# A change to a kernel

A Trainium2 kernel in raw Bass. Each change is traced through the code before it is run; then its result is given, and at the end why.

## The inputs

The reference program's inputs, by name, type and shape:

~~~text
L0_attn_x: float32 [8, 512, 128]
L0_attn_time_decay: float32 [128]
L0_attn_time_first: float32 [128]
L0_attn_W_tm: float32 [128, 384]
L0_attn_g1: float32 [128]
L0_attn_b1: float32 [128]
L0_attn_tmk: float32 [1, 1, 128]
L0_attn_tmv: float32 [1, 1, 128]
L0_attn_tmr: float32 [1, 1, 128]
L0_attn_W_cm: float32 [128, 512]
L0_attn_W_cp: float32 [512, 128]
L0_attn_g2: float32 [128]
L0_attn_b2: float32 [128]
L0_attn_cmk: float32 [1, 1, 128]
L0_attn_cmr: float32 [1, 1, 128]
L0_ffn_Wr: float32 [128, 8]
L0_ffn_br: float32 [8]
L0_ffn_W_up: float32 [4, 128, 341]
L0_ffn_b_up: float32 [4, 341]
L0_ffn_W_down: float32 [8, 341, 128]
L0_ffn_b_down: float32 [8, 128]
~~~

## The kernel

This version passes the check below. Parts that the changes do not touch are left out, as marked.

~~~python
from contextlib import ExitStack
import concourse.bass as bass
from concourse import mybir
ALU = mybir.AluOpType
ACT = mybir.ActivationFunctionType
F32 = mybir.dt.float32
F16 = mybir.dt.float16
BF16 = mybir.dt.bfloat16
I32 = mybir.dt.int32
U32 = mybir.dt.uint32
AX = mybir.AxisListType
PARAMS = ["time_decay", "time_first", "g1", "b1", "tmk", "tmv", "tmr", "g2", "b2", "cmk", "cmr"]
MIXES = ["tmk", "tmv", "tmr", "cmk"]
def rwkv_plus_expert_choice(nc, x, chan_cols, chan_rows, W_tm, W_cm, W_cp, Wr, br, W_up, b_up_t, W_down, b_down, out):
    B, T, C = x.shape
    E = Wr.shape[1]
    NGRP, _, F = W_up.shape
    EG = E // NGRP
    P = 128
    assert C == P and T == 4 * P and E == B and EG == 2
    Q = T // P
    NTOK = B * T
    NF = B * Q
    KTOP = NTOK // E
    NG = KTOP // P
    FJ = [min(P, F - P * j) for j in range((F + P - 1) // P)]
    NJ = W_cm.shape[1] // C
    TP = T + 2
    ROW = C + E
    PAIRS = B // 2
    LN_EPS, WKV_EPS, NEG_INF = 1e-5, 1e-8, -1e38
    LO, HI = 32, KTOP // 32
    TINY = 2.0 ** -126
    EXP_STEPS = (64, 32, 16, 8, 4, 2, 1)
    MAN_BITS = 23
    TURN_STEPS = 7
    assert len(EXP_STEPS) == 7 and 1 + TURN_STEPS * (PAIRS - 1) + 1 == MAN_BITS
    CH = P // E
    W = NTOK // CH
    xn_rows = nc.dram_tensor("xn_rows", [NTOK, ROW], F32, kind="Internal").ap()
    y_base = nc.dram_tensor("y_base", [NTOK, C], F32, kind="Internal").ap()
# ... lines 42 to 44 left out
    rows_v = xn_rows.rearrange("(f p) c -> p f c", p=P)
    ctx = ExitStack()
    with ctx:
        def sb(name, shape, dt=F32):
            return ctx.enter_context(nc.sbuf_tensor(name, shape, dt))
        def pb(name, shape, dt=F32):
            return ctx.enter_context(nc.psum_tensor(name, shape, dt))
        def sem(name):
            return ctx.enter_context(nc.semaphore(name))
        xtok = sb("xtok", [P, B, T])
        htok = sb("htok", [P, B, T])
        xT = sb("xT", [P, B, TP])
        kd = sb("kd", [P, B, T])
        st = sb("st", [P, B, TP])
        vb = sb("vb", [P, B, T])
        rb = sb("rb", [P, B, T])
        ca = sb("ca", [P, B, T])
        cb = sb("cb", [P, B, T])
        rel = vb[:, :, :].rearrange("p (s j) t -> p s j t", s=2)
        par = sb("par", [P, len(PARAMS)])
        om = sb("om", [P, len(PARAMS)])
        col = {n: par[:, i:i + 1] for i, n in enumerate(PARAMS)}
        omc = {n: om[:, i:i + 1] for i, n in enumerate(PARAMS)}
        wrow = sb("wrow", [P, T])
        mixrow = sb("mixrow", [P, len(MIXES), C])
# ... lines 70 to 78 left out
        same = sb("same", [P, P], BF16)
# ... lines 80 to 82 left out
        mv = sb("mv", [P, NF, 2])
        rs = sb("rs", [P, 2, NF])
        nt = sb("nt", [P, 2, NF])
        va = sb("va", [P, 2, NF])
        nb = sb("nb", [P, NF])
        prob = sb("prob", [P, NF, E])
        pcl = sb("pcl", [P, 2, E, CH])
        rmax = sb("rmax", [P, NF])
        pE = sb("pE", [P, W])
        hit = sb("hit", [P, W], BF16)
        cand = sb("cand", [P, 1])
        delta = sb("delta", [P, MAN_BITS])
        pw = sb("pw", [P, MAN_BITS])
        ok = sb("ok", [P, 1])
        cnt = sb("cnt", [P, 1], BF16)
        gtc = sb("gtc", [P, 1], BF16)
# ... lines 99 to 130 left out
        cps = small[:, NF * E:NF * E + 1]
# ... lines 132 to 135 left out
        kvr_ps = [(mm[0], mm[1], mv_ps), (moe[0], moe[1], tp[1])]
        kk_ps = [mm[0], mm[1], small]
        x_loaded = [sem(f"x_loaded{b}") for b in range(B)]
# ... lines 139 to 143 left out
        dve_step = sem("dve_step")
        act_step = sem("act_step")
        weights_ready = sem("weights_ready")
        rs_ready = sem("rs_ready")
        xn_ready = sem("xn_ready")
        h_ready = sem("h_ready")
        rows_stored = sem("rows_stored")
        xT_psum = sem("xT_psum")
        hT_psum = sem("hT_psum")
        xT_ready = sem("xT_ready")
        hT_ready = sem("hT_ready")
        logits_psum = sem("logits_psum")
        k_psum = sem("k_psum")
        v_psum = sem("v_psum")
        r_psum = sem("r_psum")
        k_ready = sem("k_ready")
        v_ready = sem("v_ready")
        r_ready = sem("r_ready")
        m_ready = sem("m_ready")
        ab_ready = sem("ab_ready")
        abexp_ready = sem("abexp_ready")
        s_ready = sem("s_ready")
        lns_ready = sem("lns_ready")
        e_ready = sem("e_ready")
# ... lines 168 to 171 left out
        xp_ready = sem("xp_ready")
# ... lines 173 to 178 left out
        cnt_ready = sem("cnt_ready")
        count_psum = sem("count_psum")
# ... lines 181 to 220 left out
            late.append((wdn[0:fj, :, j, :], W_down[:, P * j:P * j + fj, :].rearrange("e f c -> f e c")))
        late.append((wdn[FJ[-1]:FJ[-1] + 1, :, len(FJ) - 1, :], b_down.rearrange("(o e) c -> o e c", o=1)))
        N_LOADS, N_LATE = 16 * len(loads), 16 * len(late)
        parts = [(0, 1), (2, 3), tuple(range(4, B))]
        rs_part = {b: n + 1 for n, mine in enumerate(parts) for b in mine}
        ORDER = [("ln", 0), ("ln", 1), ("ln", 2), ("ln", 3), ("eexp", 0), ("eexp", 1), ("eexp", 2), ("eexp", 3),
                 ("gates", 0), ("gates", 1), ("gates", 2), ("gates", 3),
# ... lines 228 to 237 left out
            for b in (2 * n, 2 * n + 1) if kind in ("x1tok", "xn2T") else (n,) if kind == "x2tok" else ():
                tp_turn[kind, b] = len(tp_turn)
        def position(b):
            return (0 if b < 2 else len(EXP_STEPS) + 1 + TURN_STEPS * (b // 2 - 1)) + 4 * (b % 2)
        block = ctx.enter_context(nc.Block())
        @block.sync
        def _(sp):
            def tiles(t, b):
                return t[:, b, :].rearrange("p (q c) -> p q c", q=Q)
            for b in range(B):
                sp.dma_start(tiles(xtok, b), x_v[b, :, :, :]).then_inc(x_loaded[b], 16)
            with nc.allow_non_contiguous_dma(reason="a few hundred bias values"):
                for dst, src in late:
                    sp.dma_start(dst, src).then_inc(late_loaded, 16)
            sp.dma_start(y_base.rearrange("(a n) c -> a (n c)", a=16),
                         x.rearrange("b (h t) c -> (b h) (t c)", h=2)).then_inc(base_copied, 16)
            with sp.Fori(0, PAIRS) as i:
                sp.wait_ge(xn_ready, i + 1)
                sp.dma_start(rows_v[:, bass.ts(i, 2 * Q), 0:C],
                             htok[:, bass.ts(i, 2), :].rearrange("p b (q c) -> p (b q) c", q=Q)).then_inc(rows_stored, 16)
            sp.wait_ge(prob_ready, 1)
            sp.dma_start(rows_v[:, :, C:ROW], prob[:, :, :]).then_inc(rows_stored, 16)
            sp.wait_ge(yo_added, E)
            for s in range(2):
                sp.dma_start(tiles(xtok, s), base_v[s, :, :, :]).then_inc(base_loaded[s], 16)
            with sp.Fori(1, PAIRS) as i:
                for s in range(2):
                    sp.wait_ge(base_loaded[s], i * 16)
                    sp.dma_start(tiles(xtok, i * 2 + s), base_v[i * 2 + s, :, :, :]).then_inc(base_loaded[s], 16)
            with sp.Fori(0, B) as b:
                sp.wait_ge(res_ready, b + 1)
                sp.dma_start(out_v[b, :, :, :], tiles(xtok, b)).then_inc(out_stored, 16)
            sp.wait_ge(out_stored, 16 * B)
            sp.wait_ge(rows_stored, 16 * (PAIRS + 1))
        @block.gpsimd
        def _(pool):
            n = [0]
            def link(ins):
                n[0] += 1
                ins.then_inc(pool_step, 1)
                pool.wait_ge(pool_step, n[0])
            g = nc.gpsimd
            g.memset(st[:, :, 0:1], NEG_INF)
            g.memset(weps[:, :], WKV_EPS)
            g.memset(wrow[:, :], 1.0)
            g.memset(onesw[:, :], 1.0)
            for j in range(MAN_BITS):
                g.memset(pw[:, j:j + 1], 2.0 ** -(j + 1))
            g.memset(same[:, :], 1.0)
            link(g.memset(ident[:, :], 0.0))
            by_e = same[:, :].rearrange("k (e c) -> k e c", e=E)
# ... lines 289 to 295 left out
                   base=-(NTOK // 2), channel_multiplier=1, allow_small_or_imprecise_dtypes=True)
            g.affine_select(out=ident[:, :], in_=ident[:, :], compare_op=ALU.not_equal, fill=1.0, base=0,
                            pattern=[[-1, P]], channel_multiplier=1).then_inc(consts_ready, 1)
            pool.wait_ge(w_loaded, N_LOADS)
            g.tensor_scalar(om[:, :], par[:, :], -1.0, 1.0, ALU.mult, ALU.add)
            g.tensor_scalar(wrow[:, :], wrow[:, :], col["time_decay"], None, ALU.mult)
            g.tensor_tensor(wtm[:, :], wtm[:, :], mixrow[:, 0:3, :].rearrange("p n c -> p (n c)"), ALU.mult)
            link(g.tensor_tensor(wcm[:, :].rearrange("p (j c) -> p j c", j=NJ), wcm[:, :].rearrange("p (j c) -> p j c", j=NJ),
                                 mixrow[:, 3:4, :].broadcast_to([P, NJ, C]), ALU.mult))
            pool.sem_inc(weights_ready, 1)
            pool.wait_ge(rows_stored, 16 * (PAIRS + 1))
            pool.wait_ge(base_copied, 16)
            pool.wait_ge(idx_ready, 1)
            def gather(e):
                for k in range(NG):
                    g.indirect_dma_start(out=gath[:, e, k, :], out_offset=None, in_=xn_rows[:, :],
                                         in_offset=bass.IndirectOffsetOnAxis(ap=idx[:, e * NG + k:e * NG + k + 1], axis=0),
                                         ).then_inc(gathered[e], 16)
            def scatter(e):
                s = e % 2
                pool.wait_ge(yo_ready, e + 1)
                for k in range(NG):
                    g.indirect_dma_start(out=y_base[:, :],
                                         out_offset=bass.IndirectOffsetOnAxis(ap=idx[:, e * NG + k:e * NG + k + 1], axis=0),
                                         in_=yo[:, s, k, :], in_offset=None, compute_op=ALU.add).then_inc(scattered[s], 16)
            def landed(e):
                pool.wait_ge(scattered[e % 2], 16 * NG * (e // 2 + 1))
                pool.sem_inc(yo_added, 1)
# ... lines 324 to 337 left out
        def _(act):
# ... lines 339 to 342 left out
            for b in range(B):
                act.wait_ge(xT_psum, b + 1)
                a.copy(xT[:, b, 1:T + 1], tp[b % 2][:, :]).then_inc(xT_ready, 1)
                act.wait_ge(rs_ready, rs_part[b])
                act.wait_ge(x_loaded[b], 16)
                for q in range(Q):
                    f = b * Q + q
                    last = a.activation(vb[:, b, P * q:P * q + P], xtok[:, b, P * q:P * q + P], ACT.Identity,
                                        bias=nb[:, f:f + 1], scale=rs[:, 1, f:f + 1])
                last.then_inc(h_ready, 1)
            act.wait_ge(lmax_ready, 1)
            a.activation(prob[:, :, :], prob[:, :, :], ACT.Exp).then_inc(lexp_ready, 1)
            act.wait_ge(w_loaded, N_LOADS)
            def h_channel_major(b):
                act.wait_ge(hT_psum, b + 1)
                a.activation(ca[:, b, :], tp[b == 1][:, :], ACT.Identity, bias=col["b1"], scale=col["g1"]).then_inc(hT_ready, 1)
            def abexp(i):
                act.wait_ge(ab_ready, i + 1)
                a.activation(ca[:, 2 * i:2 * i + 2, :], ca[:, 2 * i:2 * i + 2, :], ACT.Exp, scale=-1.0)
                a.activation(cb[:, 2 * i:2 * i + 2, :], cb[:, 2 * i:2 * i + 2, :], ACT.Exp).then_inc(abexp_ready, 1)
            h_channel_major(0)
            h_channel_major(1)
            h_channel_major(2)
            h_channel_major(3)
            for i in range(PAIRS):
                abexp(i)
                if i < PAIRS - 2:
                    h_channel_major(2 * i + 4)
                    h_channel_major(2 * i + 5)
            def ln(i):
                act.wait_ge(s_ready, 2 * i + 2)
                a.activation(st[:, 2 * i:2 * i + 2, 0:T], st[:, 2 * i:2 * i + 2, 0:T], ACT.Ln,
                             bias=weps[:, 0:1]).then_inc(lns_ready, 1)
            def eexp(i):
                act.wait_ge(e_ready, i + 1)
                a.activation(ca[:, 2 * i:2 * i + 2, :], ca[:, 2 * i:2 * i + 2, :], ACT.Exp, scale=-1.0)
                a.activation(cb[:, 2 * i:2 * i + 2, :], cb[:, 2 * i:2 * i + 2, :], ACT.Exp).then_inc(eexp_ready, 1)
            def gates(i):
                act.wait_ge(e_ready, i + 1)
                a.activation(kd[:, 2 * i:2 * i + 2, :], kd[:, 2 * i:2 * i + 2, :], ACT.Sigmoid, bias=col["time_first"])
                a.activation(rb[:, 2 * i:2 * i + 2, :], rb[:, 2 * i:2 * i + 2, :], ACT.Sigmoid).then_inc(gates_ready, 1)
            def expert(e):
                s = e % 2
                act.wait_ge(gT_psum, e + 1)
                a.copy(xg[:, s, :], moe[s][:, :]).then_inc(xg_ready, 1)
                if e == 0:
                    act.wait_ge(mid_ones, 1)
                    act.wait_ge(late_loaded, N_LATE)
                for j, fj in enumerate(FJ):
                    act.wait_ge(up_psum, e * len(FJ) + (j + 1))
                    a.activation(mid[0:fj, s, j, :], moe[(s + 1 + j) % 2][0:fj, :], ACT.Silu,
                                 bias=bup[0:fj, e // EG, j:j + 1]).then_inc(mid_ready, 1)
                act.wait_ge(down_psum, e + 1)
                if e >= 2:
                    act.wait_ge(yo_added, e - 1)
                for k in range(NG):
                    last = a.activation(yo[:, s, k, :], moe[s][:, C * k:C * k + C], ACT.Copy,
                                        scale=gath[:, e, k, C + e:C + e + 1])
                last.then_inc(yo_ready, 1)
            def x1tok(i):
                for b in (2 * i, 2 * i + 1):
                    n = tp_turn["x1tok", b]
                    act.wait_ge(tp_filled, n + 1)
                    a.copy(ca[:, b, :], tp[n % 2][:, :]).then_inc(tp_copied, 1)
            def xn2T(i):
                for b in (2 * i, 2 * i + 1):
                    n = tp_turn["xn2T", b]
                    act.wait_ge(tp_filled, n + 1)
                    a.activation(rb[:, b, :], tp[n % 2][:, :], ACT.Identity, bias=col["b2"], scale=col["g2"])\
                        .then_inc(tp_copied, 1)
            def rr(i):
                act.wait_ge(z_ready, i + 1)
                a.activation(cb[:, 2 * i:2 * i + 2, :], cb[:, 2 * i:2 * i + 2, :], ACT.Sigmoid).then_inc(rr_ready, 1)
# ... lines 416 to 422 left out
            def x2tok(b):
                n = tp_turn["x2tok", b]
                act.wait_ge(tp_filled, n + 1)
                a.copy(ca[:, b, :], tp[n % 2][:, :]).then_inc(tp_copied, 1)
# ... lines 427 to 430 left out
        def _(dve):
# ... lines 432 to 434 left out
            def link(ins):
                per[0] += 1
                ins.then_inc(dve_step, 1)
                dve.wait_ge(dve_step, per[1] + (steps[0] + per[0]))
            def turn(i, size):
                steps[0] += per[0] if not isinstance(per[1], int) or per[1] == 0 else 0
                per[0], per[1] = 0, i * size
            def turned(size, turns):
                assert per[0] == size, (per[0], size)
                steps[0] += size * turns
                per[0], per[1] = 0, 0
            def statistics(t, b):
                for q in range(Q):
                    last = v.bn_stats(stats[:, b * Q + q, :], t[:, b, P * q:P * q + P])
                return last
            def aggregate(b):
                for q in range(Q):
                    last = v.bn_aggr(mv[:, b * Q + q, :], stats[:, b * Q + q, :])
                return last
            def rsqrt(k, part):
                y, t, u = rs[:, 0:k, part], nt[:, 0:k, part], va[:, 0:k, part]
                link(v.tensor_scalar(t.bitcast(I32), u.bitcast(I32), 1, None, ALU.arith_shift_right))
                link(v.tensor_scalar(y.bitcast(I32), t.bitcast(I32), -1.0, float(0x5F3759DF), ALU.mult, ALU.add))
                for _ in range(3):
                    link(v.tensor_tensor(t, y, y, ALU.mult))
                    link(v.tensor_tensor(t, t, u, ALU.mult))
                    link(v.tensor_scalar(t, t, -0.5, 1.5, ALU.mult, ALU.add))
                    link(v.tensor_tensor(y, y, t, ALU.mult))
            def normalise(dst, src, b, k):
                for q in range(Q):
                    f = b * Q + q
                    last = v.tensor_scalar(dst[:, b, P * q:P * q + P], src[:, b, P * q:P * q + P], mv[:, f, 0:1],
                                           rs[:, k, f:f + 1], ALU.subtract, ALU.mult)
                return last
            for mine in parts:
                for b in mine:
                    dve.wait_ge(x_loaded[b], 16)
                    last = statistics(xtok, b)
                link(last)
                for b in mine:
                    last = aggregate(b)
                link(last)
                part = slice(mine[0] * Q, (mine[-1] + 1) * Q)
                v.tensor_scalar(va[:, 0, part], mv[:, part, 1], LN_EPS, None, ALU.add)
                link(v.tensor_scalar(va[:, 1, part], mv[:, part, 1], 1.0 + LN_EPS, LN_EPS * LN_EPS, ALU.mult, ALU.add))
                rsqrt(2, part)
                v.scalar_tensor_tensor(nb[:, part], mv[:, part, 0], -1.0, rs[:, 1, part], ALU.mult, ALU.mult)\
                    .then_inc(rs_ready, 1)
                for b in mine:
                    last = normalise(htok, xtok, b, 0)
                    if b % 2:
                        last.then_inc(xn_ready, 1)
            def mix(dst, b, name, psum, psum_sem, ready, first=0):
                dve.wait_ge(psum_sem, b + (1 + first))
                v.scalar_tensor_tensor(dst[:, b, :], xT[:, b, 0:T], omc[name], psum[:, :],
                                       ALU.mult, ALU.add).then_inc(ready, 1)
            def coefficients(i, ready):
                d = kd[:, bass.ts(i, 2), :]
                v.tensor_scalar(ca[:, bass.ts(i, 2), :], d, col["time_decay"], 0.0, ALU.subtract, ALU.max)
                v.tensor_scalar(cb[:, bass.ts(i, 2), :], d, col["time_decay"], 0.0, ALU.subtract, ALU.min)\
                    .then_inc(ready, 1)
            dve.wait_ge(logits_psum, B)
            dve.wait_ge(w_loaded, N_LOADS)
# ... lines 498 to 501 left out
            dve.wait_ge(xT_ready, B)
            v.tensor_copy(xT[:, :, 0:1], xT[:, :, 1:2]).then_inc(xp_ready, 1)
            dve.wait_ge(lexp_ready, 1)
            link(v.tensor_reduce(rmax[:, :], prob[:, :, :], AX.X, ALU.add))
            link(v.reciprocal(rmax[:, :], rmax[:, :]))
            v.tensor_tensor(prob[:, :, :], prob[:, :, :], rmax[:, :].unsqueeze(2).broadcast_to([P, NF, E]), ALU.mult)\
                .then_inc(prob_ready, 1)
            dve.wait_ge(prob_ready, 1)
            for h in range(2):
                last = v.tensor_scalar(pcl[:, h, :, :].rearrange("p e c -> p c e"), prob[:, h:NF:2, :], TINY, None, ALU.max)
            last.then_inc(pcl_ready, 1)
            def reach():
                with nc.allow_low_precision(reason="counts up to 256 are exact in bfloat16"):
                    v.tensor_scalar(hit[:, :], pE[:, :], cand[:, 0:1], 0.0, ALU.is_ge, ALU.add, accum_out=cnt[:, 0:1])\
                        .then_inc(cnt_ready, 1)
            def exponent_step(n):
                dve.wait_ge(count_psum, n + 1)
                h = EXP_STEPS[n] / 2
                if h >= 1:
                    link(v.tensor_scalar(ok[:, :], cps, KTOP - 0.5, 2.0 ** h - 2.0 ** -h, ALU.is_ge, ALU.mult))
                    link(v.scalar_tensor_tensor(cand[:, :], ok[:, :], 2.0 ** -h, cand[:, :], ALU.add, ALU.mult))
                    reach()
            def mantissa_step(n, nxt):
                dve.wait_ge(count_psum, n + len(EXP_STEPS) + 1)
                link(v.tensor_scalar(ok[:, :], cps, KTOP - 0.5, 0.5, ALU.is_ge, ALU.subtract))
                link(v.scalar_tensor_tensor(cand[:, :], ok[:, :], delta[:, bass.ds(nxt, 1)], cand[:, :], ALU.mult, ALU.add))
                reach()
            def running_max(b):
                dve.wait_ge(k_ready, b + 1)
                v.tensor_tensor_scan(st[:, b, 1:T + 1], wrow[:, :], kd[:, b, :], NEG_INF,
                                     ALU.add, ALU.max).then_inc(m_ready, 1)
            def below_max(i):
                dve.wait_ge(m_ready, i * 2 + 2)
                link(v.tensor_tensor(kd[:, bass.ts(i, 2), :], kd[:, bass.ts(i, 2), :], st[:, bass.ts(i, 2), 0:T], ALU.subtract))
            def mix_k(b, s):
                mix(kd, b, "tmk", kvr_ps[s][0], k_psum, k_ready)
            def mix_v(b, s):
                mix(vb, b, "tmv", kvr_ps[s][1], v_psum, v_ready)
            def mix_r(b, s):
                mix(rb, b, "tmr", kvr_ps[s][2], r_psum, r_ready)
            dve.wait_ge(xp_ready, 1)
            v.memset(cand[:, :], TINY * 2.0 ** EXP_STEPS[0])
            dve.wait_ge(weights_ready, 1)
            dve.wait_ge(pE_psum, 1)
            link(v.tensor_copy(pE[:, :], pt_ps))
            dve.sem_inc(pE_ready, 1)
            reach()
            n = 0
            for b in range(2):
                for op in (mix_k, mix_v, mix_r):
                    op(b, b)
                    exponent_step(n)
                    n += 1
                if b == 0:
                    running_max(0)
                    exponent_step(n)
                    n += 1
            link(v.tensor_scalar(ok[:, :], cps, KTOP - 0.5, 0.5, ALU.is_ge, ALU.mult))
            link(v.scalar_tensor_tensor(cand[:, :], ok[:, :], 0.5, cand[:, :], ALU.add, ALU.mult))
            link(v.tensor_scalar(delta[:, :], pw[:, :], cand[:, 0:1], None, ALU.mult))
            link(v.tensor_scalar(cand[:, :], cand[:, :], 1.5, None, ALU.mult))
            reach()
            running_max(1)
            mantissa_step(0, 0)
            below_max(0)
            coefficients(0, ab_ready)
            with dve.Fori(1, PAIRS) as i:
                turn(i - 1, 2 * TURN_STEPS + 1)
                for s in range(2):
                    b = i * 2 + s
                    for n, op in enumerate((mix_k, mix_v, mix_r)):
                        op(b, s)
                        mantissa_step(i * TURN_STEPS + (4 * s + n + 1 - TURN_STEPS), i * TURN_STEPS + (4 * s + n + 1 - TURN_STEPS))
                    running_max(b)
                    if s == 0:
                        mantissa_step(i * TURN_STEPS + (4 - TURN_STEPS), i * TURN_STEPS + (4 - TURN_STEPS))
                below_max(i)
                coefficients(i, ab_ready)
            turned(2 * TURN_STEPS + 1, PAIRS - 1)
            dve.wait_ge(count_psum, len(EXP_STEPS) + MAN_BITS)
            link(v.tensor_scalar(ok[:, :], cps, KTOP - 0.5, 1.0, ALU.is_ge, ALU.subtract))
            link(v.scalar_tensor_tensor(cand[:, :], ok[:, :], delta[:, MAN_BITS - 1:MAN_BITS], cand[:, :], ALU.mult, ALU.add))
            def exp_sum(b):
                dve.wait_ge(abexp_ready, b // 2 + 1)
                v.tensor_tensor_scan(st[:, b, 1:T + 1], ca[:, b, :], cb[:, b, :], 1.0, ALU.mult, ALU.add)\
                    .then_inc(s_ready, 1)
# ... lines 588 to 609 left out
            link(v.tensor_scalar(slot_lo[:, :], slot[:, :], LO - 1, None, ALU.bitwise_and))
            v.tensor_copy(hi16[:, :], slot_hi[:, :])
            link(v.tensor_copy(lo16[:, :], slot_lo[:, :]))
            dve.wait_ge(rows_stored, 16 * (PAIRS + 1))
            dve.wait_ge(h_ready, B)
            for h in range(HI):
                last = v.tensor_scalar(oh_hi[:, h, :], hi16[:, :], float(h), None, ALU.is_equal)
            link(last)
            v.tensor_tensor(oh_hi[:, :, :], oh_hi[:, :, :], centred[:, :].unsqueeze(1).broadcast_to([P, HI, 2 * P]), ALU.mult)
# ... lines 619 to 623 left out
            def above_state(i):
                dve.wait_ge(lns_ready, i + 1)
                link(v.tensor_tensor(kd[:, bass.ts(i, 2), :], kd[:, bass.ts(i, 2), :], st[:, bass.ts(i, 2), 0:T], ALU.subtract))
                coefficients(i, e_ready)
# ... lines 628 to 650 left out
            def attended(i):
# ... lines 652 to 659 left out
                link(v.tensor_tensor(x1, y, x1, ALU.add))
                v.tensor_copy(xT[:, pr, 0:1], xT[:, pr, T:T + 1]).then_inc(x1_ready, 1)
            def normalise_x1(i):
                mine = (2 * i, 2 * i + 1)
# ... lines 664 to 669 left out
                link(last)
                part = slice(mine[0] * Q, (mine[-1] + 1) * Q)
                link(v.tensor_scalar(va[:, 0, part], mv[:, part, 1], LN_EPS, None, ALU.add))
                rsqrt(1, part)
                for b in mine:
                    normalise(ca, ca, b, 0).then_inc(xn2_ready, 1)
            def mix_terms(i):
                pr = slice(2 * i, 2 * i + 2)
                xp = xT[:, pr, 0:T]
                v.tensor_scalar(kd[:, pr, :], xp, omc["cmk"], None, ALU.mult)
                link(v.tensor_scalar(cb[:, pr, :], xp, omc["cmr"], None, ALU.mult))
            def receptance(i):
                pr = slice(2 * i, 2 * i + 2)
                dve.wait_ge(tp_copied, tp_turn["xn2T", 2 * i + 1] + 1)
                v.scalar_tensor_tensor(cb[:, pr, :], rb[:, pr, :], col["cmr"], cb[:, pr, :], ALU.mult, ALU.add)\
                    .then_inc(z_ready, 1)
# ... lines 686 to 692 left out
            def x2(b):
                dve.wait_ge(vv_psum, b + 1)
                dve.wait_ge(rr_ready, b // 2 + 1)
                link(v.tensor_tensor(st[:, b, 0:T], mv_ps[:, :], cb[:, b, :], ALU.mult))
                v.tensor_tensor(st[:, b, 0:T], st[:, b, 0:T], xT[:, b, 1:T + 1], ALU.add).then_inc(x2_ready, 1)
# ... lines 698 to 708 left out
        def _(pe):
            t = nc.tensor
            def wait(s, value):
                if value > 0:
                    pe.wait_ge(s, value)
# ... lines 714 to 730 left out
            def h_transposed(b):
                wait(h_ready, b + 1)
                wait(hT_ready, 1 if b == 2 else b if b > 2 else 0)
                for q in range(Q):
                    last = t.transpose(tp[b == 1][:, P * q:P * q + P], vb[:, b, P * q:P * q + P], ident[:, :])
                last.then_inc(hT_psum, 1)
            def kvr(b, n):
                ready, done = ((k_ready, k_psum), (v_ready, v_psum), (r_ready, r_psum))[n]
                wait(hT_ready, b + 1)
                wait(ready, b - 1)
                t.matmul(kvr_ps[b % 2][n][:, :], wtm[:, C * n:C * n + C], ca[:, b, :], start=True, stop=True).then_inc(done, 1)
            h_transposed(0)
            h_transposed(1)
            pe.wait_ge(weights_ready, 1)
            kvr(0, 0)
            pe.wait_ge(pcl_ready, 1)
            for h in range(2):
                last = t.transpose(pt_ps[:, P * h:P * h + P], pcl[:, h, :, :].rearrange("p e c -> p (e c)"), ident[:, :])
            last.then_inc(pE_psum, 1)
            kvr(0, 1)
            kvr(0, 2)
            for n in range(len(EXP_STEPS) + MAN_BITS):
                pe.wait_ge(cnt_ready, n + 1)
                if n == 0:
                    pe.wait_ge(pE_ready, 1)
                t.matmul(cps, same[:, :], cnt[:, :], start=True, stop=True).then_inc(count_psum, 1)
                for b in range(1, B):
                    if b >= 2 and n == position(b) - 5:
                        h_transposed(b)
                    if n in range(position(b) - 4, position(b) - 1):
                        kvr(b, n - (position(b) - 4))
            pe.wait_ge(ties_ready, 1)
            t.matmul(sel_ps[:, 0:1], same[:, :], gtc[:, :], start=True, stop=True)
            t.matmul(sel_ps[:, 1:2], earlier[:, :], eqc[:, :], start=True, stop=True).then_inc(ties_psum, 1)
            pe.wait_ge(selc_ready, 1)
            t.matmul(sel_ps[:, 2:3], earlier[:, :], selc[:, :], start=True, stop=True).then_inc(selc_psum, 1)
            pe.wait_ge(slot_ready, 1)
            for h in range(2):
                last = t.transpose(sl_ps[:, P * h:P * h + P], eq[:, P * h:P * h + P], ident[:, :])
            last.then_inc(slot_psum, 1)
            pe.wait_ge(onehot_ready, 1)
            for e in range(E):
                for f in range(NF):
# ... lines 774 to 777 left out
            def expert(e):
                s = e % 2
                if e == 0:
                    pe.wait_ge(late_loaded, N_LATE)
                pe.wait_ge(gathered[e], 16 * NG)
                wait(mid_ready, len(FJ) * e)
                wait(yo_ready, e - 1)
                for k in range(NG):
                    last = t.transpose(moe[s][:, P * k:P * k + P], gath[:, e, k, 0:C], ident[:, :])
                last.then_inc(gT_psum, 1)
                wait(yo_ready, e)
                wait(xg_ready, e + 1)
                for j, fj in enumerate(FJ):
                    if j == 2:
                        wait(mid_ready, len(FJ) * e + 1)
                    t.matmul(moe[(s + 1 + j) % 2][0:fj, :], wup[:, e // EG, P * j:P * j + fj], xg[:, s, :],
                             start=True, stop=True).then_inc(up_psum, 1)
                wait(mid_ready, len(FJ) * (e + 1))
                for k in range(NG):
                    for j, fj in enumerate(FJ):
                        rows = fj + (j == len(FJ) - 1)
                        last = t.matmul(moe[s][:, C * k:C * k + C], mid[0:rows, s, j, P * k:P * k + P],
                                        wdn[0:rows, e, j, :], start=(j == 0), stop=(j == len(FJ) - 1))
                last.then_inc(down_psum, 1)
            def transposed(kind, b, src):
                n = tp_turn[kind, b]
                wait(tp_copied, n - 1)
                for q in range(Q):
                    last = t.transpose(tp[n % 2][:, P * q:P * q + P], src[:, P * q:P * q + P], ident[:, :])
                last.then_inc(tp_filled, 1)
            def x1tok(i):
                pe.wait_ge(x1_ready, i + 1)
                if i == 0:
                    pe.wait_ge(idx_ready, 1)
                for b in (2 * i, 2 * i + 1):
                    transposed("x1tok", b, xT[:, b, 1:T + 1])
            def xn2T(i):
                for b in (2 * i, 2 * i + 1):
                    pe.wait_ge(xn2_ready, b + 1)
                    transposed("xn2T", b, ca[:, b, :])
            def up(b):
                wait(tp_copied, tp_turn["xn2T", b] + 1)
                for j in range(NJ):
                    n = NJ * b + j
                    wait(kk_ready, n - 2)
                    t.matmul(kk_ps[n % 3][:, :], wcm[:, C * j:C * j + C], rb[:, b, :], start=True, stop=True).then_inc(kk_psum, 1)
            def down(b):
                wait(x2_ready, b)
                for j in range(NJ):
                    wait(sq_ready, NJ * b + j + 1)
                    last = t.matmul(mv_ps[:, :], wcp[:, j, :], rel[:, b % 2, j, :], start=(j == 0), stop=(j == NJ - 1))
                last.then_inc(vv_psum, 1)
            def x2tok(b):
                pe.wait_ge(x2_ready, b + 1)
                transposed("x2tok", b, st[:, b, 0:T])
# ... lines 833 to 835 left out
def kernel(**inputs):
# ... lines 837 to 852 left out
    for name, a in laid_out.items():
        a = _np.ascontiguousarray(a)
        arrays[f"in_{name}"] = a
        args.append(nc.dram_tensor(f"in_{name}", a.shape, _mybir.dt.from_np(a.dtype), kind="ExternalInput").ap())
    shape = laid_out["x"].shape
    args.append(nc.dram_tensor("out_0", shape, _mybir.dt.float32, kind="ExternalOutput").ap())
# ... lines 859 to 862 left out
~~~

## The check

Each version is built for the chip and then run in the instruction-level simulator with its race detector on. The run must end, and the outputs must be finite and agree with the reference within bounds. A version can fail by a data race, a semaphore race, a deadlock, NaN or inf, wrong values, a read of memory that it has not written, or a refusal by the build. The simulator fills memory that was never written with NaN and refuses most reads of bytes that still belong to an earlier tile.

## Change 1, to the kernel above

~~~diff
--- before.py
+++ after.py
@@ -30,7 +30,7 @@
     PAIRS = B // 2
     LN_EPS, WKV_EPS, NEG_INF = 1e-5, 1e-8, -1e38
     LO, HI = 32, KTOP // 32
-    TINY = 2.0 ** -126
+    TINY, SCALE = 2.0 ** -126, 2.0 ** 100
     EXP_STEPS = (64, 32, 16, 8, 4, 2, 1)
     MAN_BITS = 23
     TURN_STEPS = 7
@@ -63,6 +63,7 @@
         rel = vb[:, :, :].rearrange("p (s j) t -> p s j t", s=2)
         par = sb("par", [P, len(PARAMS)])
         om = sb("om", [P, len(PARAMS)])
+        negw = sb("negw", [P, 1])
         col = {n: par[:, i:i + 1] for i, n in enumerate(PARAMS)}
         omc = {n: om[:, i:i + 1] for i, n in enumerate(PARAMS)}
         wrow = sb("wrow", [P, T])
@@ -91,8 +92,7 @@
         pE = sb("pE", [P, W])
         hit = sb("hit", [P, W], BF16)
         cand = sb("cand", [P, 1])
-        delta = sb("delta", [P, MAN_BITS])
-        pw = sb("pw", [P, MAN_BITS])
+        delta = sb("delta", [P, 1])
         ok = sb("ok", [P, 1])
         cnt = sb("cnt", [P, 1], BF16)
         gtc = sb("gtc", [P, 1], BF16)
@@ -144,6 +144,7 @@
         dve_step = sem("dve_step")
         act_step = sem("act_step")
         weights_ready = sem("weights_ready")
+        mv_ready = sem("mv_ready")
         rs_ready = sem("rs_ready")
         xn_ready = sem("xn_ready")
         h_ready = sem("h_ready")
@@ -159,8 +160,10 @@
         k_ready = sem("k_ready")
         v_ready = sem("v_ready")
         r_ready = sem("r_ready")
+        r_copied = sem("r_copied")
         m_ready = sem("m_ready")
         ab_ready = sem("ab_ready")
+        relu_ready = sem("relu_ready")
         abexp_ready = sem("abexp_ready")
         s_ready = sem("s_ready")
         lns_ready = sem("lns_ready")
@@ -221,7 +224,7 @@
             late.append((wdn[0:fj, :, j, :], W_down[:, P * j:P * j + fj, :].rearrange("e f c -> f e c")))
         late.append((wdn[FJ[-1]:FJ[-1] + 1, :, len(FJ) - 1, :], b_down.rearrange("(o e) c -> o e c", o=1)))
         N_LOADS, N_LATE = 16 * len(loads), 16 * len(late)
-        parts = [(0, 1), (2, 3), tuple(range(4, B))]
+        parts = [(2 * i, 2 * i + 1) for i in range(PAIRS)]
         rs_part = {b: n + 1 for n, mine in enumerate(parts) for b in mine}
         ORDER = [("ln", 0), ("ln", 1), ("ln", 2), ("ln", 3), ("eexp", 0), ("eexp", 1), ("eexp", 2), ("eexp", 3),
                  ("gates", 0), ("gates", 1), ("gates", 2), ("gates", 3),
@@ -238,7 +241,15 @@
             for b in (2 * n, 2 * n + 1) if kind in ("x1tok", "xn2T") else (n,) if kind == "x2tok" else ():
                 tp_turn[kind, b] = len(tp_turn)
         def position(b):
-            return (0 if b < 2 else len(EXP_STEPS) + 1 + TURN_STEPS * (b // 2 - 1)) + 4 * (b % 2)
+            return (0 if b < 2 else len(EXP_STEPS) + 1 + TURN_STEPS * (b // 2 - 1)) + 3 * (b % 2)
+        def rsqrt(engine, link, k, part):
+            y, t, u = rs[:, 0:k, part], nt[:, 0:k, part], va[:, 0:k, part]
+            link(engine.tensor_scalar(y.bitcast(I32), u.bitcast(I32), -0.5, float(0x5F3759DF), ALU.mult, ALU.add))
+            for _ in range(3):
+                link(engine.tensor_tensor(t, y, y, ALU.mult))
+                link(engine.tensor_tensor(t, t, u, ALU.mult))
+                link(engine.tensor_scalar(t, t, -0.5, 1.5, ALU.mult, ALU.add))
+                link(engine.tensor_tensor(y, y, t, ALU.mult))
         block = ctx.enter_context(nc.Block())
         @block.sync
         def _(sp):
@@ -281,8 +292,6 @@
             g.memset(weps[:, :], WKV_EPS)
             g.memset(wrow[:, :], 1.0)
             g.memset(onesw[:, :], 1.0)
-            for j in range(MAN_BITS):
-                g.memset(pw[:, j:j + 1], 2.0 ** -(j + 1))
             g.memset(same[:, :], 1.0)
             link(g.memset(ident[:, :], 0.0))
             by_e = same[:, :].rearrange("k (e c) -> k e c", e=E)
@@ -296,13 +305,28 @@
                    base=-(NTOK // 2), channel_multiplier=1, allow_small_or_imprecise_dtypes=True)
             g.affine_select(out=ident[:, :], in_=ident[:, :], compare_op=ALU.not_equal, fill=1.0, base=0,
                             pattern=[[-1, P]], channel_multiplier=1).then_inc(consts_ready, 1)
+            for k, mine in enumerate(parts):
+                pool.wait_ge(mv_ready, k + 1)
+                part = slice(mine[0] * Q, (mine[-1] + 1) * Q)
+                g.tensor_scalar(va[:, 0, part], mv[:, part, 1], 1.0, LN_EPS, ALU.mult, ALU.add)
+                link(g.tensor_scalar(va[:, 1, part], mv[:, part, 1], 1.0 + LN_EPS, LN_EPS * LN_EPS, ALU.mult, ALU.add))
+                rsqrt(g, link, 2, part)
+                link(g.tensor_tensor(nb[:, part], mv[:, part, 0], rs[:, 1, part], ALU.mult))
+                g.tensor_scalar(nb[:, part], nb[:, part], -1.0, 0.0, ALU.mult, ALU.add).then_inc(rs_ready, 1)
             pool.wait_ge(w_loaded, N_LOADS)
             g.tensor_scalar(om[:, :], par[:, :], -1.0, 1.0, ALU.mult, ALU.add)
+            g.tensor_scalar(negw[:, :], col["time_decay"], -1.0, 0.0, ALU.mult, ALU.add)
             g.tensor_scalar(wrow[:, :], wrow[:, :], col["time_decay"], None, ALU.mult)
             g.tensor_tensor(wtm[:, :], wtm[:, :], mixrow[:, 0:3, :].rearrange("p n c -> p (n c)"), ALU.mult)
             link(g.tensor_tensor(wcm[:, :].rearrange("p (j c) -> p j c", j=NJ), wcm[:, :].rearrange("p (j c) -> p j c", j=NJ),
                                  mixrow[:, 3:4, :].broadcast_to([P, NJ, C]), ALU.mult))
             pool.sem_inc(weights_ready, 1)
+            pool.wait_ge(xp_ready, 1)
+            pool.wait_ge(rows_stored, 16 * PAIRS)
+            for b in range(B):
+                link(g.tensor_scalar(htok[:, b, :], xT[:, b, 0:T], omc["tmr"], None, ALU.mult))
+                pool.wait_ge(r_copied, b + 1)
+                g.tensor_tensor(rb[:, b, :], rb[:, b, :], htok[:, b, :], ALU.add).then_inc(r_ready, 1)
             pool.wait_ge(rows_stored, 16 * (PAIRS + 1))
             pool.wait_ge(base_copied, 16)
             pool.wait_ge(idx_ready, 1)
@@ -356,19 +380,27 @@
             def h_channel_major(b):
                 act.wait_ge(hT_psum, b + 1)
                 a.activation(ca[:, b, :], tp[b == 1][:, :], ACT.Identity, bias=col["b1"], scale=col["g1"]).then_inc(hT_ready, 1)
+            def copy_r(b):
+                act.wait_ge(r_psum, b + 1)
+                a.copy(rb[:, b, :], kvr_ps[b % 2][2][:, :]).then_inc(r_copied, 1)
             def abexp(i):
                 act.wait_ge(ab_ready, i + 1)
+                act.wait_ge(r_psum, 2 * i + 2)
+                a.activation(ca[:, 2 * i:2 * i + 2, :], kd[:, 2 * i:2 * i + 2, :], ACT.Relu, bias=negw[:, 0:1]).then_inc(relu_ready, 1)
+                act.wait_ge(relu_ready, i + 1)
                 a.activation(ca[:, 2 * i:2 * i + 2, :], ca[:, 2 * i:2 * i + 2, :], ACT.Exp, scale=-1.0)
                 a.activation(cb[:, 2 * i:2 * i + 2, :], cb[:, 2 * i:2 * i + 2, :], ACT.Exp).then_inc(abexp_ready, 1)
-            h_channel_major(0)
-            h_channel_major(1)
-            h_channel_major(2)
-            h_channel_major(3)
             for i in range(PAIRS):
+                if i == 0:
+                    h_channel_major(0)
+                    h_channel_major(1)
+                copy_r(2 * i)
+                if i < PAIRS - 1:
+                    h_channel_major(2 * i + 2)
+                copy_r(2 * i + 1)
+                if i < PAIRS - 1:
+                    h_channel_major(2 * i + 3)
                 abexp(i)
-                if i < PAIRS - 2:
-                    h_channel_major(2 * i + 4)
-                    h_channel_major(2 * i + 5)
             def ln(i):
                 act.wait_ge(s_ready, 2 * i + 2)
                 a.activation(st[:, 2 * i:2 * i + 2, 0:T], st[:, 2 * i:2 * i + 2, 0:T], ACT.Ln,
@@ -379,6 +411,8 @@
                 a.activation(cb[:, 2 * i:2 * i + 2, :], cb[:, 2 * i:2 * i + 2, :], ACT.Exp).then_inc(eexp_ready, 1)
             def gates(i):
                 act.wait_ge(e_ready, i + 1)
+                if i == 0:
+                    act.wait_ge(r_ready, B)
                 a.activation(kd[:, 2 * i:2 * i + 2, :], kd[:, 2 * i:2 * i + 2, :], ACT.Sigmoid, bias=col["time_first"])
                 a.activation(rb[:, 2 * i:2 * i + 2, :], rb[:, 2 * i:2 * i + 2, :], ACT.Sigmoid).then_inc(gates_ready, 1)
             def expert(e):
@@ -451,46 +485,34 @@
                 for q in range(Q):
                     last = v.bn_aggr(mv[:, b * Q + q, :], stats[:, b * Q + q, :])
                 return last
-            def rsqrt(k, part):
-                y, t, u = rs[:, 0:k, part], nt[:, 0:k, part], va[:, 0:k, part]
-                link(v.tensor_scalar(t.bitcast(I32), u.bitcast(I32), 1, None, ALU.arith_shift_right))
-                link(v.tensor_scalar(y.bitcast(I32), t.bitcast(I32), -1.0, float(0x5F3759DF), ALU.mult, ALU.add))
-                for _ in range(3):
-                    link(v.tensor_tensor(t, y, y, ALU.mult))
-                    link(v.tensor_tensor(t, t, u, ALU.mult))
-                    link(v.tensor_scalar(t, t, -0.5, 1.5, ALU.mult, ALU.add))
-                    link(v.tensor_tensor(y, y, t, ALU.mult))
             def normalise(dst, src, b, k):
                 for q in range(Q):
                     f = b * Q + q
                     last = v.tensor_scalar(dst[:, b, P * q:P * q + P], src[:, b, P * q:P * q + P], mv[:, f, 0:1],
                                            rs[:, k, f:f + 1], ALU.subtract, ALU.mult)
                 return last
-            for mine in parts:
-                for b in mine:
-                    dve.wait_ge(x_loaded[b], 16)
-                    last = statistics(xtok, b)
-                link(last)
-                for b in mine:
-                    last = aggregate(b)
-                link(last)
-                part = slice(mine[0] * Q, (mine[-1] + 1) * Q)
-                v.tensor_scalar(va[:, 0, part], mv[:, part, 1], LN_EPS, None, ALU.add)
-                link(v.tensor_scalar(va[:, 1, part], mv[:, part, 1], 1.0 + LN_EPS, LN_EPS * LN_EPS, ALU.mult, ALU.add))
-                rsqrt(2, part)
-                v.scalar_tensor_tensor(nb[:, part], mv[:, part, 0], -1.0, rs[:, 1, part], ALU.mult, ALU.mult)\
-                    .then_inc(rs_ready, 1)
-                for b in mine:
-                    last = normalise(htok, xtok, b, 0)
-                    if b % 2:
-                        last.then_inc(xn_ready, 1)
+            for n in range(len(parts) + 1):
+                if n < len(parts):
+                    for b in parts[n]:
+                        dve.wait_ge(x_loaded[b], 16)
+                        last = statistics(xtok, b)
+                    link(last)
+                    for b in parts[n]:
+                        last = aggregate(b)
+                    last.then_inc(mv_ready, 1)
+                if n >= 1:
+                    dve.wait_ge(rs_ready, n)
+                    for b in parts[n - 1]:
+                        last = normalise(htok, xtok, b, 0)
+                    last.then_inc(xn_ready, 1)
             def mix(dst, b, name, psum, psum_sem, ready, first=0):
                 dve.wait_ge(psum_sem, b + (1 + first))
                 v.scalar_tensor_tensor(dst[:, b, :], xT[:, b, 0:T], omc[name], psum[:, :],
                                        ALU.mult, ALU.add).then_inc(ready, 1)
             def coefficients(i, ready):
                 d = kd[:, bass.ts(i, 2), :]
-                v.tensor_scalar(ca[:, bass.ts(i, 2), :], d, col["time_decay"], 0.0, ALU.subtract, ALU.max)
+                if ready is e_ready:
+                    v.tensor_scalar(ca[:, bass.ts(i, 2), :], d, col["time_decay"], 0.0, ALU.subtract, ALU.max)
                 v.tensor_scalar(cb[:, bass.ts(i, 2), :], d, col["time_decay"], 0.0, ALU.subtract, ALU.min)\
                     .then_inc(ready, 1)
             dve.wait_ge(logits_psum, B)
@@ -508,7 +530,7 @@
                 .then_inc(prob_ready, 1)
             dve.wait_ge(prob_ready, 1)
             for h in range(2):
-                last = v.tensor_scalar(pcl[:, h, :, :].rearrange("p e c -> p c e"), prob[:, h:NF:2, :], TINY, None, ALU.max)
+                last = v.tensor_scalar(pcl[:, h, :, :].rearrange("p e c -> p c e"), prob[:, h:NF:2, :], TINY, SCALE, ALU.max, ALU.mult)
             last.then_inc(pcl_ready, 1)
             def reach():
                 with nc.allow_low_precision(reason="counts up to 256 are exact in bfloat16"):
@@ -521,11 +543,12 @@
                     link(v.tensor_scalar(ok[:, :], cps, KTOP - 0.5, 2.0 ** h - 2.0 ** -h, ALU.is_ge, ALU.mult))
                     link(v.scalar_tensor_tensor(cand[:, :], ok[:, :], 2.0 ** -h, cand[:, :], ALU.add, ALU.mult))
                     reach()
-            def mantissa_step(n, nxt):
+            def mantissa_step(n):
                 dve.wait_ge(count_psum, n + len(EXP_STEPS) + 1)
                 link(v.tensor_scalar(ok[:, :], cps, KTOP - 0.5, 0.5, ALU.is_ge, ALU.subtract))
-                link(v.scalar_tensor_tensor(cand[:, :], ok[:, :], delta[:, bass.ds(nxt, 1)], cand[:, :], ALU.mult, ALU.add))
+                link(v.scalar_tensor_tensor(cand[:, :], ok[:, :], delta[:, 0:1], cand[:, :], ALU.mult, ALU.add))
                 reach()
+                v.tensor_scalar(delta[:, :], delta[:, :], 0.5, None, ALU.mult)
             def running_max(b):
                 dve.wait_ge(k_ready, b + 1)
                 v.tensor_tensor_scan(st[:, b, 1:T + 1], wrow[:, :], kd[:, b, :], NEG_INF,
@@ -537,50 +560,46 @@
                 mix(kd, b, "tmk", kvr_ps[s][0], k_psum, k_ready)
             def mix_v(b, s):
                 mix(vb, b, "tmv", kvr_ps[s][1], v_psum, v_ready)
-            def mix_r(b, s):
-                mix(rb, b, "tmr", kvr_ps[s][2], r_psum, r_ready)
             dve.wait_ge(xp_ready, 1)
-            v.memset(cand[:, :], TINY * 2.0 ** EXP_STEPS[0])
+            v.memset(cand[:, :], TINY * SCALE * 2.0 ** EXP_STEPS[0])
             dve.wait_ge(weights_ready, 1)
             dve.wait_ge(pE_psum, 1)
             link(v.tensor_copy(pE[:, :], pt_ps))
             dve.sem_inc(pE_ready, 1)
             reach()
-            n = 0
             for b in range(2):
-                for op in (mix_k, mix_v, mix_r):
-                    op(b, b)
-                    exponent_step(n)
-                    n += 1
-                if b == 0:
-                    running_max(0)
-                    exponent_step(n)
-                    n += 1
+                mix_k(b, b)
+                exponent_step(3 * b)
+                mix_v(b, b)
+                exponent_step(3 * b + 1)
+                running_max(b)
+                exponent_step(3 * b + 2)
+            below_max(0)
+            exponent_step(6)
             link(v.tensor_scalar(ok[:, :], cps, KTOP - 0.5, 0.5, ALU.is_ge, ALU.mult))
             link(v.scalar_tensor_tensor(cand[:, :], ok[:, :], 0.5, cand[:, :], ALU.add, ALU.mult))
-            link(v.tensor_scalar(delta[:, :], pw[:, :], cand[:, 0:1], None, ALU.mult))
+            link(v.tensor_scalar(delta[:, :], cand[:, :], 0.5, None, ALU.mult))
             link(v.tensor_scalar(cand[:, :], cand[:, :], 1.5, None, ALU.mult))
             reach()
-            running_max(1)
-            mantissa_step(0, 0)
-            below_max(0)
             coefficients(0, ab_ready)
+            mantissa_step(0)
             with dve.Fori(1, PAIRS) as i:
                 turn(i - 1, 2 * TURN_STEPS + 1)
                 for s in range(2):
                     b = i * 2 + s
-                    for n, op in enumerate((mix_k, mix_v, mix_r)):
-                        op(b, s)
-                        mantissa_step(i * TURN_STEPS + (4 * s + n + 1 - TURN_STEPS), i * TURN_STEPS + (4 * s + n + 1 - TURN_STEPS))
+                    mix_k(b, s)
+                    mantissa_step(i * TURN_STEPS + (3 * s + 1 - TURN_STEPS))
+                    mix_v(b, s)
+                    mantissa_step(i * TURN_STEPS + (3 * s + 2 - TURN_STEPS))
                     running_max(b)
-                    if s == 0:
-                        mantissa_step(i * TURN_STEPS + (4 - TURN_STEPS), i * TURN_STEPS + (4 - TURN_STEPS))
+                    mantissa_step(i * TURN_STEPS + (3 * s + 3 - TURN_STEPS))
                 below_max(i)
+                mantissa_step(i * TURN_STEPS)
                 coefficients(i, ab_ready)
             turned(2 * TURN_STEPS + 1, PAIRS - 1)
             dve.wait_ge(count_psum, len(EXP_STEPS) + MAN_BITS)
             link(v.tensor_scalar(ok[:, :], cps, KTOP - 0.5, 1.0, ALU.is_ge, ALU.subtract))
-            link(v.scalar_tensor_tensor(cand[:, :], ok[:, :], delta[:, MAN_BITS - 1:MAN_BITS], cand[:, :], ALU.mult, ALU.add))
+            link(v.scalar_tensor_tensor(cand[:, :], ok[:, :], delta[:, 0:1], cand[:, :], ALU.mult, ALU.add))
             def exp_sum(b):
                 dve.wait_ge(abexp_ready, b // 2 + 1)
                 v.tensor_tensor_scan(st[:, b, 1:T + 1], ca[:, b, :], cb[:, b, :], 1.0, ALU.mult, ALU.add)\
@@ -612,6 +631,7 @@
             link(v.tensor_copy(lo16[:, :], slot_lo[:, :]))
             dve.wait_ge(rows_stored, 16 * (PAIRS + 1))
             dve.wait_ge(h_ready, B)
+            dve.wait_ge(r_ready, B)
             for h in range(HI):
                 last = v.tensor_scalar(oh_hi[:, h, :], hi16[:, :], float(h), None, ALU.is_equal)
             link(last)
@@ -670,7 +690,7 @@
                 link(last)
                 part = slice(mine[0] * Q, (mine[-1] + 1) * Q)
                 link(v.tensor_scalar(va[:, 0, part], mv[:, part, 1], LN_EPS, None, ALU.add))
-                rsqrt(1, part)
+                rsqrt(v, link, 1, part)
                 for b in mine:
                     normalise(ca, ca, b, 0).then_inc(xn2_ready, 1)
             def mix_terms(i):
@@ -735,7 +755,7 @@
                     last = t.transpose(tp[b == 1][:, P * q:P * q + P], vb[:, b, P * q:P * q + P], ident[:, :])
                 last.then_inc(hT_psum, 1)
             def kvr(b, n):
-                ready, done = ((k_ready, k_psum), (v_ready, v_psum), (r_ready, r_psum))[n]
+                ready, done = ((k_ready, k_psum), (v_ready, v_psum), (r_copied, r_psum))[n]
                 wait(hT_ready, b + 1)
                 wait(ready, b - 1)
                 t.matmul(kvr_ps[b % 2][n][:, :], wtm[:, C * n:C * n + C], ca[:, b, :], start=True, stop=True).then_inc(done, 1)
@@ -749,11 +769,12 @@
             last.then_inc(pE_psum, 1)
             kvr(0, 1)
             kvr(0, 2)
-            for n in range(len(EXP_STEPS) + MAN_BITS):
-                pe.wait_ge(cnt_ready, n + 1)
+            for n in range(-1, len(EXP_STEPS) + MAN_BITS):
                 if n == 0:
                     pe.wait_ge(pE_ready, 1)
-                t.matmul(cps, same[:, :], cnt[:, :], start=True, stop=True).then_inc(count_psum, 1)
+                if n >= 0:
+                    pe.wait_ge(cnt_ready, n + 1)
+                    t.matmul(cps, same[:, :], cnt[:, :], start=True, stop=True).then_inc(count_psum, 1)
                 for b in range(1, B):
                     if b >= 2 and n == position(b) - 5:
                         h_transposed(b)
@@ -765,6 +786,7 @@
             pe.wait_ge(selc_ready, 1)
             t.matmul(sel_ps[:, 2:3], earlier[:, :], selc[:, :], start=True, stop=True).then_inc(selc_psum, 1)
             pe.wait_ge(slot_ready, 1)
+            pe.wait_ge(r_copied, B)
             for h in range(2):
                 last = t.transpose(sl_ps[:, P * h:P * h + P], eq[:, P * h:P * h + P], ident[:, :])
             last.then_inc(slot_psum, 1)
~~~

### Trace

1. The hunks in order.
 - `SCALE` is added, and `pcl` is scaled by 2^100.
 - `negw` [P,1] is added, `pw` is dropped, and `delta` shrinks to [P,1].
 - Semaphores `mv_ready`, `r_copied` and `relu_ready` are added.
 - `parts` becomes four pairs, and `position` uses 3*(b%2).
 - `rsqrt` is shared by both engines and loses its shift.
 - Pool computes `va`, `rs`, `nt` and `nb`, then `negw`, then adds the receptance term through `htok` into `rb`.
 - ACT copies r from PSUM and computes the Relu of `kd` with bias `negw` into `ca`. `gates` waits on `r_ready`.
 - DVE pipelines the statistics, drops `mix_r`, and reorders the search.
 - PE starts at n=-1, waits on `r_copied` in `kvr`, and waits again before `sl_ps`.

2. Constants: `1 + TURN_STEPS * (PAIRS - 1) + 1 == MAN_BITS` gives PAIRS=4 and B=8. Counting reaches: 1 initial, 6 from exponent steps 0..5, 1 before the mantissa, and 22 mantissa steps (0, then 7 in each of 3 turns). The total is 30, equal to 7+23. Step 6 has h=0.5, so it only waits. For i=1 the arguments are 1,2,3,4,5,6,7; for i=3 they end at 21. Links per turn: 7*2 plus one in `below_max` make 15 = `2 * TURN_STEPS + 1`. The counts agree.

3. Is `delta` right with one column? It starts at cand/2 before cand becomes 1.5 times itself, and halves after each step. After 22 halvings it is 2^-23 of the base, the old last column. The halving is unlinked, but the next step's `link(... ok ...)` follows it on DVE, and its wait precedes the next `delta` read. That link also covers the earlier write, because ScalarE and VectorE queues are strict FIFO by the Trainium skill. The largest candidate is 2^(-26+64+63)=2^101, which is finite.

4. Statistics handoff. DVE's last `bn_aggr` of a pair increments `mv_ready`. Pool waits for k+1, links every dependent operation, and its last write of `nb` raises `rs_ready`. DVE processes pair n's statistics before waiting for `rs_ready` n, so at n=1 it has already signalled 2 and waits for 1; at n=4 it only waits for 4. No cycle appears. ACT uses `rs_part`, now 1..4. `mv`, `va`, `rs`, `nt` and `nb` are used as SBUF tensors, legal for Pool. `xn_ready` still gets four increments.

5. PE schedule. Positions are 0,3,8,11,15,18,22,25. `kvr(1,*)` runs at n=-1,0,1, `h_transposed(2)` at 3, `kvr(2,*)` at 4,5,6, `h_transposed(3)` at 6, and `kvr(3,*)` at 7,8,9. ACT runs h0, h1, copy_r(0), h2, copy_r(1), h3, abexp(0), copy_r(2), h4.
 - `kvr(3,0)` needs `hT_ready` 4: copy_r(1) needs r_psum 2 (n=1) and h3 needs the transpose at n=6.
 - `kvr(4,0)` at n=11 needs h4, after abexp(0). `ab_ready` 1 needs only count 7, copy_r(2) needs r_psum 3 (n=6), and h4 needs the transpose at n=10.
 - `kvr(6,0)` at n=18 needs abexp(1), whose `coefficients(1)` follows mantissa step 7, waiting for count 15 (n=14).
 - `kvr(7,2)` at n=23 needs `r_copied` 6, whose copy needs r_psum 7 (n=20).
 No deadlock is found.

6. PSUM reuse. `kvr(b, 2)` waits for `r_copied` b-1, so the bank used by b-2 has been copied. `tp[1]` is first overwritten by r at b=1 after `hT_ready` 2. At n=-1 `kvr(1,0)` writes `moe[0]` before `pE_ready`; whether `pt_ps` shares that bank is in the omitted allocation lines (132 to 135), so no claim is made.

7. Relu path. `abexp` waits for `ab_ready`, then r_psum 2i+2, so all three matmuls reading `ca` of the pair are done before the overwrite. `negw` is written before `weights_ready`, which DVE awaits before its `ab_ready`. `relu_ready` orders the in-place Exp. Closed.

8. Receptance buffers. `rb` is written by ACT, updated by Pool after `r_copied` b+1, and read by `gates` after `r_ready` 8. `xT` is read by Pool after `xp_ready`, and DVE waits for `r_ready` 8 before the one-hot work. Those edges hold.

9. Is `htok` free when Pool overwrites it? Pool runs `pool.wait_ge(rows_stored, 16 * PAIRS)`, that is 64, then writes `htok[:, b, :]`. SP reads `htok` in four stores, each `.then_inc(rows_stored, 16)`. SP then waits for `prob_ready` and issues a fifth DMA, `rows_v[:, :, C:ROW]` from `prob`, also `.then_inc(rows_stored, 16)`. The maximum is 80.

10. Can the fifth DMA's increments help meet 64? SP does not wait on `rows_stored` between the fourth and fifth DMA. `prob_ready` comes from DVE after `lexp_ready`, which does not depend on the stores landing. Pool's preceding wait, `xp_ready`, is raised before `prob_ready` and holds nothing back on SP. So all five may be in flight. For example, stores 0..2 give 48, store 3 gives 10, and the prob store gives 6: 64 is reached with six engines of store 3 still reading `htok`.

11. Does one SP queue order them? The Trainium skill states in its DMA page that completion is not FIFO per issuing engine, and that two DMAs in flight sharing one semaphore can let a wait pass before the earlier one has landed. A prefix value of 64 among 80 is therefore not proof of the first four. The other `rows_stored` waits use `16 * (PAIRS + 1)`, the full total, which has no such ambiguity. Elsewhere the kernel avoids intermediate waits: `x_loaded[b]` is one semaphore each, and `base_loaded[s]` is awaited before its next DMA.

12. Could another edge save it? `r_copied` comes from ACT and PE and says nothing about SP's stores. The first `htok` write even precedes the `r_copied` wait. `prob` is not stored after any Pool signal. Nothing closes it, so the wait is ambiguous and the consequence is Pool overwriting rows a store still reads.

13. Weighing: the arithmetic, link counts and schedule hold. The fault met first is the intermediate `rows_stored` wait, met by increments of either the htok stores or the prob store. Its symptom could also be reported as a data race on `htok`, but the cause is the semaphore. The remaining doubt is whether the detector treats stores on one queue as completing in order. The forecast is a semaphore race.

Verdict before the run: it fails with a semaphore race (chance of passing: 24 in 100).

### Result

The version failed with a semaphore race.

~~~text
SemaphoreRace: SP (I-96) increments semaphore 120:rows_stored from 64 to 80 and is not ordered after Pool (I-320)'s wait for it >= 64, which can be met by SP (I-92) (incremented it to 16), SP (I-92) (incremented it to 32), SP (I-92) (incremented it to 48), SP (I-92) (incremented it to 64) and also by SP (I-92) (incremented it to 32), SP (I-92) (incremented it to 48), SP (I-92) (incremented it to 64) and this update: on hardware the wait may pass after either.
~~~

## Trying a fix

Steps 9 to 12 found it: SP (I-96), the `prob` store, raises `rows_stored` from 64 to 80; Pool (I-320) waits for 64, meant for SP (I-92)'s four `htok` stores. A repair must order I-96 after those increments; an SP wait needs no new semaphore.

~~~diff
--- before.py
+++ after.py
@@ -268,4 +268,5 @@
                              htok[:, bass.ts(i, 2), :].rearrange("p b (q c) -> p (b q) c", q=Q)).then_inc(rows_stored, 16)
             sp.wait_ge(prob_ready, 1)
+            sp.wait_ge(rows_stored, 16 * PAIRS)
             sp.dma_start(rows_v[:, :, C:ROW], prob[:, :, :]).then_inc(rows_stored, 16)
             sp.wait_ge(yo_added, E)
~~~

SP issues the `prob` store only after all 64 increments of the `htok` stores, so no part of its 16 can meet Pool's wait early. The total stays 80 and the later waits keep their counts. The four stores are already issued and depend on nothing behind the new wait, so no deadlock arises. The remaining risk is a fault this one hid, likely `kvr(1, 0)` at n=-1 if `pt_ps`, in left-out lines, shares `moe[0]`. Chance of passing: 81 in 100.

The patched version passed the check.

The pass confirms that the repaired wait satisfies the race detector and that the new SP wait brings no deadlock; the patched version was not run on a chip. The patch cures the fault, giving up the overlap of the `prob` store with the `htok` stores. "A repair must order I-96 after those increments" is false: Pool could wait for `16 * (PAIRS + 1)` instead. The `pt_ps` remark guesses at left-out lines.

## Why change 1 failed

An increment that a wait did not count is safe when ordered after the wait, or after the increments it counted; the `prob` store had neither order. The Trainium skill's DMA page gives the ground: completion is not FIFO per issuing engine. Before the change, the printed waits on `rows_stored` asked only for the full total. By that page a chip could be harmed too: wrong rows could reach `xn_rows`. That harm was not run.

The trace in hindsight. Steps 9 to 11 decided it, with the real cause.

Step 5 is false in "needs `r_copied` 6, whose copy needs r_psum 7 (n=20)": the sixth copy is copy_r(5), needing `r_psum` 6, from `kvr(5,2)` at n=16. Its no-deadlock conclusion stands.

Step 12 is false in "`prob` is not stored after any Pool signal": DVE runs `dve.wait_ge(rs_ready, n)`, raised by Pool, before it makes `prob`. No Pool signal after the wait for 64 is involved, so the conclusion holds.

Step 11's "Elsewhere the kernel avoids intermediate waits" is too broad: `sp.wait_ge(base_loaded[s], i * 16)` also asks for less than the final total. It is safe because SP issues the next DMA on `base_loaded[s]` only after that wait.

Step 6 left the `pt_ps` bank open on left-out lines; the patched version passed in the simulator with that order, which does not settle the chip. The result settles step 13's doubt for this wait: the detector does not take the increments of these two stores on `rows_stored` as ordered by their queue.

To carry over. For a wait for less than a DMA semaphore's final total, check whether another DMA on that semaphore is ordered neither after the wait nor after the increments that the wait counts. If one is, issue order on one queue does not make the wait mean that the counted transfers landed.
